# A change to a kernel

A Trainium2 kernel in raw Bass. Each change is traced through the code before it is run; then its result is given, and at the end why.

## The inputs

The reference program's inputs, by name, type and shape:

~~~text
x: float32 [4, 256, 256]
ctx_512: float32 [4, 256, 64]
mask_SxS2_bk1: bool [256, 256]
mask_BxS2_bf0: bool [4, 256]
L0_xattn_Wq: float32 [64, 64]
L0_xattn_bq: float32 [64]
L0_xattn_Wk: float32 [64, 64]
L0_xattn_bk: float32 [64]
L0_ffn_classifier_w: float32 [12, 256]
L0_ffn_e_score_correction_bias: float32 [12]
L0_ffn_gate_w: float32 [8, 128, 256]
L0_ffn_up_w: float32 [8, 128, 256]
L0_ffn_down_w: float32 [8, 256, 128]
L1_ffn_gate_w: float32 [256, 8]
L1_ffn_up_w: float32 [256, 1024]
L1_ffn_down_w: float32 [1024, 256]
L1_ffn_expert_weight: float32 [256, 256]
L1_ffn_ln_gamma: float32 [256]
L1_ffn_ln_beta: float32 [256]
L2_xattn_q_norm_w: float32 [256]
L2_xattn_k_norm_w: float32 [64]
L2_xattn_w_out: float32 [256, 256]
L2_ffn_Wgate: float32 [32, 256]
L2_ffn_Wg: float32 [32, 256, 128]
L2_ffn_Wu: float32 [32, 256, 128]
L2_ffn_Wd: float32 [32, 128, 256]
L3_ffn_gate_w: float32 [8, 256]
L3_ffn_expert_w: float32 [8, 256, 256]
L3_ffn_expert_b: float32 [8, 256]
~~~

## The kernel

This version passes the check below. Parts that the changes do not touch are left out, as marked.

~~~python
from contextlib import ExitStack
import numpy as np
import concourse.bass as bass
from concourse import mybir
F32 = mybir.dt.float32
F32R = mybir.dt.float32r
BF16 = mybir.dt.bfloat16
I32 = mybir.dt.int32
U8 = mybir.dt.uint8
U32 = mybir.dt.uint32
ALU = mybir.AluOpType
ACT = mybir.ActivationFunctionType
AX_X = mybir.AxisListType.X
P = 128
B, S, H = 4, 256, 256
TOK = B * S
TILES = TOK // P
HALF = TOK // 2
CTX = 64
EPS = 1e-5
ROOT_GUESS = float(0x5F3759DF)
MASKED = -3.0e38
TURN_BANKS = {"a": ((0, 2), (6, 7)), "f": ((0, 1), (2, 3)), "o": ((0, 1), (2, 3))}
SPREAD_BANK = 2
PROJECT_BANKS = (0, 1, 6, 7)
MAX_BANK = 0
ST_BANK = 2
OT_BANK, SUM_BANK = 6, 7
G_BANK, U_BANK, LOGIT_BANK = 4, 5, 7
ROUTED = (12, 8, 32, 8)
ROUTER_AT = (0, 12, 20, 52)
SENTINEL = -3.0e38
TAKEN = 3.0e38
class Chain:
    def __init__(self, eng, sem):
        self.eng, self.sem, self.n = eng, sem, 0
    def mark(self, ins):
        ins.then_inc(self.sem, 1)
        self.n += 1
    def join(self):
        self.eng.wait_ge(self.sem, self.n)
    def step(self, ins):
        self.mark(ins)
        self.join()
def product3(pe, out, parts, start, stop):
    ins = None
    for n, (Lh, Ll, Rh, Rl) in enumerate(parts):
        first, last = n == 0, n == len(parts) - 1
        pe.matmul(out, Lh, Rh, start=start and first, stop=False, skip_group_check=True)
        pe.matmul(out, Lh, Rl, start=False, stop=False, skip_group_check=True)
        ins = pe.matmul(out, Ll, Rh, start=False, stop=stop and last, skip_group_check=True)
    return ins
TURNS = ("f0", "a1", "f1", "a2", "o2", "f2", "a3", "f3")
def z_at(tag, n):
    return TILES * TURNS.index(tag) + n
def bank_at(tag, n):
    return 4 * TURNS.index(tag) + n
class Head:
    def __init__(self, D, causal, before, peer=None):
        self.D, self.causal = D, causal
        self.HJ = P // D
        self.KJ = self.HJ // 4
        self.R = 4 * D + 2
        self.scale = D ** -0.5
        self.steps = 2 * B
        self.units = self.steps * self.KJ
        self.chunks = 3 if causal else 4
        self.bufs = 4 if causal else 3
        self.tile = "c" if causal else "g"
        self.first = peer.first + peer.steps if peer else 0
        self.step0 = before.step0 + before.steps if before else 0
        self.unit0 = before.unit0 + before.units if before else 0
        self.chunk0 = before.chunk0 + before.units * before.chunks if before else 0
    def buf(self, n):
        return (self.first + n) % self.bufs
    def uses(self, n):
        return (self.first + n) // self.bufs + 1
    def q_sem(self, n):
        return f"a_{self.tile}q{self.buf(n)}"
    def k_sem(self, n):
        return f"a_{self.tile}k{self.buf(n)}"
    def m_sem(self, n):
        return f"a_{self.tile}m{self.buf(n)}"
def build(nc, a, out):
    ctx = ExitStack()
    with ctx:
        def sb(name, shape, dt=F32):
            return ctx.enter_context(nc.sbuf_tensor(name, list(shape), dt))
        sems = {}
        def sem(name):
            if name not in sems:
                sems[name] = ctx.enter_context(nc.semaphore(name))
            return sems[name]
        ps = ctx.enter_context(nc.psum_tensor("ps", [P, 8, 512], F32))
# ... lines 95 to 149 left out
        def pair_of(flat, at, rows=P, n=512):
            return flat[0:rows, at:at + 2 * n].rearrange("p (a b) -> p a b", a=2)
# ... lines 152 to 172 left out
        kst8 = nc.dram_tensor("kst8", [32, 8, TOK], F32).ap()
        kst16 = nc.dram_tensor("kst16", [64, 4, TOK], F32).ap()
        wsc = {L: nc.dram_tensor(f"wsc{L}", [ROUTED[L], TOK], F32).ap() for L in (0, 2)}
        def routers(L, j, parts=2):
            return router_s[:, j, 0:parts, ROUTER_AT[L]:ROUTER_AT[L] + ROUTED[L]]
# ... lines 178 to 180 left out
        NEXP = {0: 8, 1: 8, 2: 32}
        WCOLS = {0: 768, 1: 512, 2: 768}
        def units(hd):
            return range(hd.units + hd.KJ + 4)
        def stages(hd, s):
            return s, s - hd.KJ - 2, s - hd.KJ - 3, s - hd.KJ - 4
# ... lines 187 to 196 left out
        def b3(pair):
            return brow[:, pair // 2, (pair % 2) * 512:(pair % 2 + 1) * 512]
# ... lines 199 to 233 left out
            def experts(L):
                pk = a[f"experts{L}"]
                def raw_load(pair, eb):
                    sp.dma_start(raw[:, eb, 0:WCOLS[L]], pk[2 * pair + eb, :, :]).then_inc(sem(f"f{L}_raw{eb}"), 16)
                def row_load(pair, eb):
                    sp.dma_start(spread[:, eb, :].bitcast(F32), wsc[L][2 * pair + eb, :].partition_broadcast(P)
                                 ).then_inc(sem(f"f{L}_row{eb}"), 16)
                gated = L != 1
                if L == 0:
                    sp.wait_ge(sem("pads"), 1)
                if L > 0:
                    sp.wait_ge(sem(f"f{L-1}_split0"), NEXP[L - 1] // 2)
                    sp.wait_ge(sem(f"f{L-1}_split1"), NEXP[L - 1] // 2)
                raw_load(0, 0)
                raw_load(0, 1)
                if gated:
                    sp.wait_ge(sem(f"f{L}_wT"), 1)
                    sp.dma_start(wsc[L][:, :], wT[0:ROUTED[L], :]).then_inc(sem(f"f{L}_wsc"), 16)
                    sp.wait_ge(sem(f"f{L}_wsc"), 16)
                    row_load(0, 1)
                with sp.Fori(1, NEXP[L] // 2) as pair:
                    for eb in (0, 1):
                        sp.wait_ge(sem(f"f{L}_split{eb}"), pair)
                        raw_load(pair, eb)
                        if gated:
                            sp.wait_ge(sem(f"f{L}_hm"), pair * 4 + (2 * eb - 2))
                            row_load(pair, eb)
            def attention(L):
                hd = grouped[L]
                sp.wait_ge(sem("lo_ready"), bank_at(f"a{L}", 2))
                def step_load(n):
                    b, j = divmod(n, 2)
                    if n == 4:
                        sp.wait_ge(sem("lo_ready"), bank_at(f"a{L}", 4))
                    if n >= hd.bufs:
                        sp.wait_ge(sem("a_st1"), hd.unit0 + (n - hd.bufs + 1) * hd.KJ)
                    cols = slice(b * S, b * S + S)
                    for part, src in enumerate((zh, zl, zh, zl)):
                        sp.dma_start(stacked(hd, n, part * hd.D, (part + 1) * hd.D).bitcast(F32),
                                     src[:, j, cols].bitcast(F32)).then_inc(sem(hd.q_sem(n)), 16)
                for n in range(3):
                    step_load(n)
                for n in range(hd.steps):
                    sp.wait_ge(sem("a_mlo"), hd.step0 + n + 1)
                    for part in (0, 1):
                        row = 4 * hd.D + part
                        sp.dma_start(stacked(hd, n, row, row + 1).bitcast(F32),
                                     mT[0:2 * hd.HJ, n % 2, part, :].bitcast(F32)).then_inc(sem(hd.m_sem(n)), 16)
                    if 1 <= n < hd.steps - 2:
                        step_load(n + 2)
# ... lines 284 to 399 left out
            def experts(L):
                cols = WCOLS[L]
                n_pair = NEXP[L] // 2
                if L == 1:
                    pool.wait_ge(sem("k16_stored"), 64)
                if L > 0:
                    pool.wait_ge(sem(f"f{L-1}_down"), 2 * NEXP[L - 1])
                def split(pair, eb, peeled):
                    pool.wait_ge(sem(f"f{L}_raw{eb}"), 16 * (pair + 1))
                    if not peeled:
                        pool.wait_ge(sem(f"f{L}_down"), pair * 4 + (2 * eb - 2))
                    pool.tensor_tensor(wh[:, eb, 0:cols], raw[:, eb, 0:cols], one[:, :].broadcast_to([P, cols]),
                                       ALU.mult).then_inc(sem(f"f{L}_hi{eb}"), 1)
                    pool.wait_ge(sem(f"f{L}_hi{eb}"), pair + 1)
                    pool.tensor_tensor(wl[:, eb, 0:cols], raw[:, eb, 0:cols], wh[:, eb, 0:cols].bitcast(F32),
                                       ALU.subtract).then_inc(sem(f"f{L}_split{eb}"), 1)
                split(0, 0, True)
                split(0, 1, True)
                if L == 0:
                    tables()
                if L == 1:
                    rotation_tables()
                with pool.Fori(1, n_pair) as pair:
                    split(pair, 0, False)
                    split(pair, 1, False)
            def attention(L):
                hd, ks = grouped[L], (ks16 if grouped[L].causal else ks8)
                kst = kst16 if hd.causal else kst8
                pool.wait_ge(sem("lo_ready"), bank_at(f"a{L}", 2))
                if L == 1:
                    pool.wait_ge(sem("k8_stored"), 64)
                if L == 2:
                    pool.wait_ge(sem("k16_stored"), 64)
                def load(n):
                    b, j = divmod(n, 2)
                    if n >= hd.bufs:
                        pool.wait_ge(sem("a_st1"), hd.unit0 + (n - hd.bufs + 1) * hd.KJ)
                    pool.dma_start(ks[0:4 * hd.D, hd.buf(n), :].rearrange("r (k t) -> r k t", t=S).bitcast(F32),
                                   kst[:, j * hd.KJ:(j + 1) * hd.KJ, b * S:b * S + S]).then_inc(sem(hd.k_sem(n)), 16)
                    pool.dma_start(stacked(hd, n, 4 * hd.D, 4 * hd.D + 2).rearrange("r (h s) -> r h s", s=S).bitcast(F32),
                                   zeros[:, :, :].broadcast_to([2, hd.HJ, S])).then_inc(sem(hd.k_sem(n)), 16)
                def finish(n):
                    b, j = divmod(n, 2)
                    pool.wait_ge(sem("a_recip"), hd.step0 + n + 1)
                    v = att[:, n % 2, :, 0:hd.HJ * (hd.D + 1)].rearrange("p t (h d) -> p t h d", d=hd.D + 1)
                    r = attr[:, n % 2, :, 0:hd.HJ].rearrange("p t (h o) -> p t h o", o=1
                                                             ).broadcast_to([P, 2, hd.HJ, hd.D])
                    at = (slice(None), slice(2 * b, 2 * b + 2), slice(j * P, (j + 1) * P))
                    o = z[at] if hd.causal else attn[:, :, :]
                    pool.tensor_tensor(o.rearrange("p t (h d) -> p t h d", d=hd.D), v[:, :, :, 0:hd.D], r, ALU.mult
                                       ).then_inc(sem("z_ready" if hd.causal else "a_divided"), 1)
                    if not hd.causal:
                        done = n + 1 + (hd.steps if L == 3 else 0)
                        pool.wait_ge(sem("a_divided"), done)
                        pool.tensor_tensor(x[at], x[at], attn[:, :, :], ALU.add).then_inc(sem("a_done"), 1)
                        pool.wait_ge(sem("a_done"), done)
                for n in range(hd.bufs):
                    load(n)
                if L == 1:
                    keys()
                for n in range(hd.bufs, hd.steps):
                    load(n)
                    finish(n - hd.bufs)
                for n in range(hd.steps - hd.bufs, hd.steps):
                    finish(n)
            def queries():
                cut = "p (h d) -> p h d"
                for t in range(TILES):
                    pool.wait_ge(sem("a2_qn"), t + 1)
                    c.mark(pool.tensor_tensor(qsin[:, t, :].rearrange(cut, d=16)[:, :, 0:8],
                                       qn[:, t, :].rearrange(cut, d=16)[:, :, 8:16],
                                       rotation[:, 1, t % 2, :].rearrange(cut, d=16)[:, :, 0:8], ALU.mult))
                    pool.tensor_tensor(qsin[:, t, :].rearrange(cut, d=16)[:, :, 8:16],
                                       qn[:, t, :].rearrange(cut, d=16)[:, :, 0:8],
                                       rotation[:, 1, t % 2, :].rearrange(cut, d=16)[:, :, 8:16], ALU.mult
                                       ).then_inc(sem("a2_qs"), 1)
            experts(0)
            attention(1)
            experts(1)
            queries()
            attention(2)
            experts(2)
            attention(3)
            pool.wait_ge(sem("f2_down"), 2 * NEXP[2])
            for pair in range(4):
                eb = pair % 2
                pool.wait_ge(sem(f"f3_raw{eb}"), 16 * (pair // 2 + 1))
                if pair >= 2:
                    pool.wait_ge(sem("f3_y"), 8 * (pair - 1))
                pool.tensor_copy(wh[:, eb, :], raw[:, eb, :]).then_inc(sem(f"f3_hi{eb}"), 1)
                pool.wait_ge(sem(f"f3_hi{eb}"), pair // 2 + 1)
                pool.tensor_tensor(wl[:, eb, :], raw[:, eb, :], wh[:, eb, :].bitcast(F32),
                                   ALU.subtract).then_inc(sem(f"f3_split{eb}"), 1)
        @block.tensor
        def _(pe):
            def turn(tag, hf):
                pe.wait_ge(sem("z_ready"), z_at(tag, 4 * hf + 4))
                for j in (0, 1):
                    for q in range(4):
                        ins = pe.transpose(ps[:, TURN_BANKS[tag[0]][hf][j], q * P:(q + 1) * P],
                                           z[:, hf * 4 + q, j * P:(j + 1) * P], ident[:, :])
                    ins.then_inc(sem("turned"), 1)
            def attention0():
                pe.wait_ge(sem("l_ctxT"), 48)
                for m in (0, 1):
                    for hf in (0, 1):
                        pe.matmul(ps[0:CTX, 2 * m + hf, :], wqk[:, m, :], ctxT[:, hf * HALF:(hf + 1) * HALF],
                                  start=True, stop=True).then_inc(sem("a0_proj"), 1)
                pe.wait_ge(sem("a0_qk"), 4)
                for t in range(TILES):
                    b = t // 2
                    ins = pe.matmul(ps[:, 4 + t // 2, (t % 2) * S:(t % 2 + 1) * S], a0q[:, t * P:(t + 1) * P],
                                    a0k[:, b * S:(b + 1) * S], start=True, stop=True)
                    if t % 2:
                        ins.then_inc(sem("a0_scores"), 1)
            def logits(L, hf):
                pe.wait_ge(sem("lo_ready"), bank_at(f"f{L}", 2 * hf + 2))
                if L == 0:
                    pe.wait_ge(sem("router_split"), 1)
                E = ROUTED[L]
                for t in range(4 * hf, 4 * hf + 4):
                    tok = slice(t * P, (t + 1) * P)
                    o = ps[:, LOGIT_BANK, t * 2 * E:(t + 1) * 2 * E]
                    for j in (0, 1):
                        pe.matmul(o, zh[:, j, tok], routers(L, j), start=j == 0, stop=False, skip_group_check=True)
                        ins = pe.matmul(o[:, 0:E], zl[:, j, tok], routers(L, j, 1), start=False, stop=j == 1,
                                        skip_group_check=True)
                ins.then_inc(sem("logits"), 1)
            def experts(L):
                gated = L != 1
                n_pair = NEXP[L] // 2
                def up(eb, hf, bank, at, signal):
                    tok = slice(hf * HALF, (hf + 1) * HALF)
                    parts = [(wh[:, eb, at + k * P:at + (k + 1) * P], wl[:, eb, at + k * P:at + (k + 1) * P],
                              zh[:, k, tok], zl[:, k, tok]) for k in (0, 1)]
                    product3(pe, ps[:, bank, :], parts, True, True).then_inc(sem(signal), 1)
                def down(unit, eb, hf, first, last):
                    if L == 1 and first and hf == 0:
                        pe.wait_ge(sem("f1_moe_read"), 4)
                    pe.wait_ge(sem(f"f{L}_hl"), unit + 1)
                    at = WCOLS[L] - H
                    for hb in (0, 1):
                        cols = slice(at + hb * P, at + (hb + 1) * P)
                        ins = product3(pe, ps[:, 2 * hb + hf, :],
                                       [(wh[:, eb, cols], wl[:, eb, cols], hh[:, hf, :], hl[:, hf, :])], first, last)
                    ins.then_inc(sem(f"f{L}_down"), 1)
                def pair_units(pair, first, last):
                    for eb in (0, 1):
                        pe.wait_ge(sem(f"f{L}_split{eb}"), pair + 1)
                        for hf in (0, 1):
                            k = 2 * eb + hf
                            unit = pair * 4 + k
                            start = first and k == 0
                            if gated:
                                early = first and k < 2
# ... lines 555 to 589 left out
                def turn_weights(L):
                    E = ROUTED[L]
# ... lines 592 to 614 left out
            def attention(L):
                hd, ks = grouped[L], (ks16 if grouped[L].causal else ks8)
                D, KJ = hd.D, hd.KJ
# ... lines 618 to 626 left out
                def max_chunk(U, c):
                    n, k = divmod(U, KJ)
                    C = U * hd.chunks + c
                    if C >= 2:
                        pe.wait_ge(sem("a_max"), hd.chunk0 + C - 1)
                    out = ps[:, MAX_BANK + C % 2, :]
                    if not hd.causal:
                        st, hp = divmod(c, 2)
                        for i in (0, 1):
                            h = 4 * k + 2 * hp + i
                            ins = pe.matmul(out[:, i * S:(i + 1) * S], q_of(n, h, h + 1, st * P, st * P + P),
                                            k_of(n, k, 0, S), start=i == 0, stop=i == 1, skip_group_check=True)
                    elif c == 0:
                        for i in range(4):
                            h = 4 * k + i
                            pe.matmul(out[:, i * P:(i + 1) * P], q_of(n, h, h + 1, 0, P),
                                      k_of(n, k, 0, P), start=i == 0, stop=False, skip_group_check=True)
                        ins = pe.matmul(out, identb[:, :], mask_q[:, :], start=False, stop=True, skip_group_check=True)
                    else:
                        for i in (0, 1):
                            h = 4 * k + 2 * (c - 1) + i
                            pe.matmul(out[:, i * S:(i + 1) * S], q_of(n, h, h + 1, P, S),
                                      k_of(n, k, 0, S), start=i == 0, stop=False, skip_group_check=True)
                        ins = pe.matmul(out.rearrange("p (h t) -> p h t", t=S)[:, :, P:S], identb[:, :],
                                        mask_q[:, 0:S], start=False, stop=True, skip_group_check=True)
                    ins.then_inc(sem("a_rows"), 1)
# ... lines 653 to 672 left out
                def values(U):
                    n, k = divmod(U, KJ)
                    b, j = divmod(n, 2)
                    if U >= 2:
                        pe.wait_ge(sem("a_ot"), hd.unit0 + U - 1)
                    for tt in (0, 1):
                        pe.wait_ge(sem(f"a_e{tt}"), hd.unit0 + U + 1)
                        for h in range(4):
                            o = ps[32 * h:32 * h + 32, OT_BANK, U % 2 * S:U % 2 * S + S]
                            w = S
                            if hd.causal and tt == 1:
                                o, w = o[:, P:S], P
                            ins = pe.matmul(o, v[:, 2 * b + tt, j * KJ + k, :], e[:, U % 2, tt, h * w:(h + 1) * w],
                                            start=tt == 0, stop=tt == 1, skip_group_check=True)
                    ins.then_inc(sem("a_pv"), 1)
                def gather(U):
                    pe.wait_ge(sem("a_ot"), hd.unit0 + U + 1)
                    if U >= 1:
                        pe.wait_ge(sem("a_att"), hd.unit0 + U)
                    w = 4 * (D + 1)
                    for st in (0, 1):
                        ins = pe.matmul(ps[:, SUM_BANK, st * w:(st + 1) * w], ot[:, U % 2, st * P:st * P + P], sel[:, :],
                                        start=st == 0, stop=st == 1, skip_group_check=True)
                    ins.then_inc(sem("a_sum"), 1)
                def turn_max(n, gathered):
                    pe.wait_ge(sem("a_max"), hd.chunk0 + (n + 1) * KJ * hd.chunks)
                    if gathered:
                        pe.wait_ge(sem("a_att"), hd.unit0 + gathered)
                    pe.transpose(ps[0:2 * hd.HJ, SUM_BANK, 384:512],
                                 mx[:, n % 2, 0:2 * hd.HJ], ident[:, :]).then_inc(sem("a_mt"), 1)
                for s in units(hd):
                    mU, sU, vU, gU = stages(hd, s)
                    if mU < hd.units:
                        if mU % KJ == 0:
                            pe.wait_ge(sem(hd.q_sem(mU // KJ)), 64 * hd.uses(mU // KJ))
                            pe.wait_ge(sem(hd.k_sem(mU // KJ)), 32 * hd.uses(mU // KJ))
                        max_chunk(mU, 0)
                    if mU == KJ:
                        pe.wait_ge(sem("lo_ready"), bank_at(f"a{L}", 4))
                    if mU % KJ == 0 and 0 < mU <= hd.units:
                        turn_max(mU // KJ - 1, max(0, gU))
                    if 0 <= sU < hd.units:
                        if sU % KJ == 0:
                            pe.wait_ge(sem(hd.m_sem(sU // KJ)), 32 * hd.uses(sU // KJ))
                        scores(sU, 0)
                    if mU < hd.units:
                        max_chunk(mU, 1)
                    if 0 <= sU < hd.units:
                        scores(sU, 1)
                    if mU < hd.units:
                        max_chunk(mU, 2)
                    if 0 <= gU < hd.units:
                        pe.wait_ge(sem("a_mlo"), hd.step0 + min(mU // KJ, hd.steps))
                        gather(gU)
                    if mU < hd.units and hd.chunks == 4:
                        max_chunk(mU, 3)
                    if 0 <= vU < hd.units:
                        values(vU)
                    if s == 0:
                        turn(f"a{L}", 1)
                    tail = s - hd.units
                    if tail == 0:
                        pe.wait_ge(sem("a_max"), hd.chunk0 + hd.units * hd.chunks)
                    if L == 2:
                        if tail == 0:
                            turn("o2", 0)
                        if tail == 2:
                            project(0)
                        continue
                    if L == 1 and tail == 0:
                        turn_keys()
                    if tail == 3:
                        if L == 1:
                            pe.wait_ge(sem("k16_split"), 2)
                        turn(f"f{L}", 0)
            def attention_end(L):
                pe.wait_ge(sem("a_att"), grouped[L].unit0 + grouped[L].units)
            def turn_keys():
                pe.wait_ge(sem("kr_ready"), 2)
                for t in range(TILES):
                    ins = pe.transpose(ps[0:CTX, t // 4, (t % 4) * P:(t % 4 + 1) * P], kr[:, t, :], ident[:, :])
                ins.then_inc(sem("kr_turned"), 1)
            def project(hf):
                pe.wait_ge(sem("lo_ready"), bank_at("o2", 2 * hf + 2))
                for i in (2 * hf, 2 * hf + 1):
                    for t in (2 * i, 2 * i + 1):
                        tok = slice(t * P, (t + 1) * P)
                        parts = [(zh[:, j, tok], zl[:, j, tok], dense_h[:, 1, j, :], dense_l[:, 1, j, :])
                                 for j in (0, 1)]
                        ins = product3(pe, ps[:, PROJECT_BANKS[i], (t % 2) * H:(t % 2 + 1) * H], parts, True, True)
                    ins.then_inc(sem("o2_y"), 1)
            def experts3():
                for pair in range(4):
                    eb = pair % 2
                    pe.wait_ge(sem(f"f3_split{eb}"), pair // 2 + 1)
                    if pair == 0:
                        pe.wait_ge(sem("bias3_ready"), 32)
                    for t in range(TILES):
                        n = pair * TILES + t
                        if n >= 4:
                            pe.wait_ge(sem("f3_add"), n - 3)
                        tok = slice(t * P, (t + 1) * P)
                        o = ps[:, n % 4, :]
                        pe.matmul(o, ones2[:, :], b3(pair), start=True, stop=False, skip_group_check=True)
                        parts = [(zh[:, j, tok], zl[:, j, tok], wh[:, eb, j * 512:(j + 1) * 512],
                                  wl[:, eb, j * 512:(j + 1) * 512]) for j in (0, 1)]
                        product3(pe, o, parts, False, True).then_inc(sem("f3_y"), 1)
            attention0()
            pe.wait_ge(sem("l_ident"), 32)
            turn("f0", 0)
            logits(0, 0)
            turn("f0", 1)
            logits(0, 1)
            experts(0)
            turn("a1", 0)
            attention(1)
            attention_end(1)
            logits(1, 0)
            turn("f1", 1)
            logits(1, 1)
            experts(1)
            turn("a2", 0)
            attention(2)
            attention_end(2)
            turn("o2", 1)
            project(1)
            turn("f2", 0)
            logits(2, 0)
            turn("f2", 1)
            logits(2, 1)
            experts(2)
            turn("a3", 0)
            attention(3)
            attention_end(3)
            logits(3, 0)
            turn("f3", 1)
            logits(3, 1)
            experts3()
        @block.scalar
        def _(act):
            def split_hi(tag, hf):
                for j in (0, 1):
                    act.wait_ge(sem("turned"), bank_at(tag, 2 * hf + j + 1))
                    act.copy(zh[:, j, hf * HALF:(hf + 1) * HALF], ps[:, TURN_BANKS[tag[0]][hf][j], :]
                             ).then_inc(sem("hi_ready"), 1)
            def centre(src, dst, n, signal, D=None):
                act.wait_ge(sem("shift_ready"), n)
                for t in range(4, TILES):
                    o, i = dst[:, t, :], src[:, t, :]
                    if D:
                        o = o.rearrange("p (j d h) -> p j d h", j=2, d=D)
                        i = i.rearrange("p (j h d) -> p j d h", j=2, d=D)
                    act.activation(o, i, ACT.Identity, bias=shift[:, t - 4:t - 3], scale=rstd[:, t:t + 1]
                                   ).then_inc(sem(signal), 1)
            def attention0():
                act.wait_ge(sem("l_ctxT"), 48)
                for m, dst in ((0, a0q), (1, a0k)):
                    for hf in (0, 1):
                        act.wait_ge(sem("a0_proj"), 2 * m + hf + 1)
                        act.activation(dst[:, hf * HALF:(hf + 1) * HALF], ps[0:CTX, 2 * m + hf, :], ACT.Identity,
                                       bias=bqk[:, m:m + 1]).then_inc(sem("a0_qk"), 1)
                centre(x, z, 1, "a0_z")
                for t in range(TILES):
                    act.wait_ge(sem("a0_nmx"), t // 4 + 1)
                    act.activation(a0s[:, t, :], a0s[:, t, :], ACT.Exp, bias=nmx[:, t:t + 1],
                                   accum_out=rsum[:, t:t + 1]).then_inc(sem("a0_exp"), 1)
            def gate(L):
                if L != 1:
                    act.wait_ge(sem(f"f{L}_gd"), 1)
                    act.activation(gp[:, :, 0:ROUTED[L]], gp[:, :, 0:ROUTED[L]], ACT.Exp).then_inc(sem(f"f{L}_ge"), 1)
            def experts(L):
                gated = L != 1
                n_pair = NEXP[L] // 2
                def pair_units(pair, first):
                    for k in range(4):
                        hf = k % 2
                        unit = pair * 4 + k
                        early = first and k < 2
                        act.wait_ge(sem(f"f{L}_g" if gated else f"f{L}_u"), unit + 1)
                        if not early:
                            act.wait_ge(sem(f"f{L}_gu" if gated else f"f{L}_hm"), unit - 1)
                        act.activation(sg[:, hf, :], ps[:, G_BANK + 2 * hf if gated else G_BANK + hf, :],
                                       ACT.Silu if gated else ACT.Relu).then_inc(sem(f"f{L}_act"), 1)
                        if gated and first and k == 0:
# ... lines 857 to 873 left out
            def attention(L):
                hd = grouped[L]
                for s in units(hd):
                    mU, sU, vU, _ = stages(hd, s)
                    if mU % hd.KJ == 0 and 0 < mU <= hd.units:
                        n = mU // hd.KJ - 1
                        act.wait_ge(sem("a_mt"), hd.step0 + n + 1)
                        if n >= 2:
                            act.wait_ge(sem(hd.m_sem(n - 2)), 32 * hd.uses(n - 2))
                        act.copy(mT[0:2 * hd.HJ, n % 2, 0, :], ps[0:2 * hd.HJ, SUM_BANK, 384:512]
                                 ).then_inc(sem("a_mhi"), 1)
                    for tt in (0, 1):
                        if 0 <= sU < hd.units:
                            act.wait_ge(sem(f"a_st{tt}"), hd.unit0 + sU + 1)
                            if sU >= 2:
                                act.wait_ge(sem("a_pv"), hd.unit0 + sU - 1)
                            if hd.causal and tt == 1:
                                dst, src = e[:, sU % 2, 1, 0:512], ps[:, ST_BANK + 2, :]
                            else:
                                dst = e[:, sU % 2, tt, :].rearrange("p (a b) -> p a b", a=2)
                                src = ps[:, ST_BANK + 2 * tt:ST_BANK + 2 * tt + 2, :]
                            act.activation(dst, src, ACT.Exp, scale=hd.scale).then_inc(sem(f"a_e{tt}"), 1)
                    if 0 <= vU < hd.units:
                        act.wait_ge(sem("a_pv"), hd.unit0 + vU + 1)
                        if vU >= 2:
                            act.wait_ge(sem("a_sum"), hd.unit0 + vU - 1)
                        act.copy(ot[:, vU % 2, 0:S], ps[:, OT_BANK, vU % 2 * S:vU % 2 * S + S]
                                 ).then_inc(sem("a_ot"), 1)
                    tail = s - hd.units
                    if L == 2 and tail == 1:
                        split_hi("o2", 0)
                    if L == 1 and tail == 1:
                        act.wait_ge(sem("kr_turned"), 1)
                        act.copy(hi16.rearrange("p (a b) -> p a b", a=2), ps[0:CTX, 0:2, :]
                                 ).then_inc(sem("k16_split"), 1)
                    if L != 2 and tail == 3:
                        split_hi(f"f{L}", 0)
            attention0()
            split_hi("f0", 0)
            split_hi("f0", 1)
            gate(0)
            experts(0)
            split_hi("a1", 0)
            centre(x, z, 2, "z_ready", 8)
            split_hi("a1", 1)
            attention(1)
            split_hi("f1", 1)
            experts(1)
            centre(x, qn, 3, "a2_qn")
            split_hi("a2", 0)
            split_hi("a2", 1)
            attention(2)
            split_hi("o2", 1)
            split_hi("f2", 0)
            split_hi("f2", 1)
            gate(2)
            experts(2)
            split_hi("a3", 0)
            centre(x, z, 4, "z_ready", 8)
            split_hi("a3", 1)
            attention(3)
            split_hi("f3", 1)
            gate(3)
        @block.vector
        def _(dve):
            c = Chain(dve, sem("dve_step"))
            halves = (0, 1)
            def hand_over():
                dve.scalar_tensor_tensor(shift[:, :], mv[:, 4:8, 0], -1.0, rstd[:, 4:8], ALU.mult, ALU.mult
                                         ).then_inc(sem("shift_ready"), 1)
            def statistics(src, t0, t1):
                for t in range(t0, t1):
                    c.mark(dve.bn_stats(bst[:, t, :], src[:, t, :]))
                c.join()
                for t in range(t0, t1):
                    c.mark(dve.bn_aggr(mv[:, t, :], bst[:, t, :]))
                c.join()
            def roots(t0, t1, scale=1.0, add=EPS):
                tiles = slice(t0, t1)
                y, w, h = rstd[:, tiles], var[:, tiles], root[:, tiles]
                c.step(dve.tensor_scalar(w, mv[:, tiles, 1], scale, add, ALU.mult, ALU.add))
                c.step(dve.tensor_scalar(y.bitcast(I32), w.bitcast(I32), -0.5, ROOT_GUESS, ALU.mult, ALU.add))
                for _ in range(3):
                    c.step(dve.tensor_tensor(h, y, y, ALU.mult))
                    c.step(dve.scalar_tensor_tensor(h, h, -0.5, w, ALU.mult, ALU.mult))
                    c.step(dve.scalar_tensor_tensor(y, h, 1.5, y, ALU.add, ALU.mult))
            def centre(src, dst, t0, t1, signal, D=None):
                for t in range(t0, t1):
                    o, i = dst[:, t, :], src[:, t, :]
                    if D:
                        o = o.rearrange("p (j d h) -> p j d h", j=2, d=D)
                        i = i.rearrange("p (j h d) -> p j d h", j=2, d=D)
                    dve.tensor_scalar(o, i, mv[:, t, 0:1], rstd[:, t:t + 1],
                                      ALU.subtract, ALU.mult).then_inc(sem(signal), 1)
            def split_lo(tag, hf):
                for j in (0, 1):
                    tok = slice(hf * HALF, (hf + 1) * HALF)
                    dve.wait_ge(sem("hi_ready"), bank_at(tag, 2 * hf + j + 1))
                    dve.tensor_tensor(zl[:, j, tok], ps[:, TURN_BANKS[tag[0]][hf][j], :],
                                      zh[:, j, tok].bitcast(F32), ALU.subtract).then_inc(sem("lo_ready"), 1)
            def attention0():
                c.step(dve.memset(ones2f[:, :], 1.0))
                c.step(dve.tensor_copy(ones2[:, :], ones2f[:, :]))
                for hf in (0, 1):
                    dve.wait_ge(sem(f"l_x{hf}"), 16)
                    statistics(x, 4 * hf, 4 * hf + 4)
                roots(0, 8)
                centre(x, z, 0, 4, "a0_z")
                hand_over()
                dve.wait_ge(sem("l_mask"), 32)
                for b in range(B):
                    c.mark(dve.tensor_tensor(mask8[:, 2 * b:2 * b + 2, :].bitcast(U32), m1,
                                             m2[:, b:b + 1, :].broadcast_to([P, 2, S // 4]), ALU.bitwise_or))
                hidden = attn[:, :, :].rearrange("p a b -> p (a b)")
                c.mark(dve.memset(hidden, MASKED))
                for hf in (0, 1):
                    dve.wait_ge(sem("a0_z"), 4 * hf + 4)
                    tiles = slice(4 * hf, 4 * hf + 4)
                    for i in (2 * hf, 2 * hf + 1):
                        dve.wait_ge(sem("a0_scores"), i + 1)
                        c.mark(dve.scalar_tensor_tensor(a0s[:, 2 * i:2 * i + 2, :],
                                                        ps[:, 4 + i, :].rearrange("p (t s) -> p t s", s=S), CTX ** -0.5,
                                                        z[:, 2 * i:2 * i + 2, :], ALU.mult, ALU.mult))
                    c.join()
                    for t in range(4 * hf, 4 * hf + 4):
                        c.mark(dve.copy_predicated(a0s[:, t, :], mask8[:, t, :], hidden))
                    c.join()
                    c.step(dve.tensor_reduce(ga[:, tiles], a0s[:, tiles, :], AX_X, ALU.max))
                    dve.tensor_scalar(nmx[:, tiles], ga[:, tiles], -1.0, None, ALU.mult).then_inc(sem("a0_nmx"), 1)
            def weights0(hf):
                dve.wait_ge(sem("a0_exp"), 4 * hf + 4)
                c.step(dve.reciprocal(gb[:, 4 * hf:4 * hf + 4], rsum[:, 4 * hf:4 * hf + 4]))
                for t in range(4 * hf, 4 * hf + 4):
                    c.mark(dve.scalar_tensor_tensor(x[:, t, :], a0s[:, t, :], gb[:, t:t + 1], x[:, t, :],
                                                    ALU.mult, ALU.add))
                c.join()
            def choose(L, k, width):
                W = width + 8 - k
                for t in range(TILES):
                    c.mark(dve.max(g8[:, t, :], gs[:, t, 0:W]))
                c.join()
                if L == 3:
                    c.mark(dve.tensor_copy(ga[:, :], g8[:, :, 0]))
                c.step(dve.memset(g8[:, :, k:8], SENTINEL))
                for t in range(TILES):
                    c.mark(dve.match_replace(gr[:, t, 0:W], g8[:, t, :], gs[:, t, 0:W], TAKEN))
                c.join()
                c.step(dve.tensor_scalar(gr[:, :, 0:width], gr[:, :, 0:width], TAKEN, None, ALU.is_equal))
            def per_tile(v, n):
                return v[:, :].rearrange("p (t o) -> p t o", o=1).broadcast_to([P, TILES, n])
            def gate(L):
                E = ROUTED[L]
                dve.wait_ge(sem("logits"), 2 * L + 2)
# ... lines 1027 to 1120 left out
                base = z if L == 1 else x
                for i in (2 * hf, 2 * hf + 1):
                    dve.wait_ge(sem(f"f{L}_back"), i + 1)
                    o = base[:, 2 * i:2 * i + 2, :]
                    c.mark(dve.tensor_tensor(o, ps[:, 4 + i, :].rearrange("p (t d) -> p t d", d=H), o, ALU.add))
                c.join()
            def attention(L):
                hd = grouped[L]
                D, KJ, HJ, d1 = hd.D, hd.KJ, hd.HJ, hd.D + 1
                def maxima(U, ch):
                    n, k = divmod(U, KJ)
                    C = U * hd.chunks + ch
                    dve.wait_ge(sem("a_rows"), hd.chunk0 + C + 1)
                    if n >= 2 and U % KJ == 0 and ch == 0:
                        dve.wait_ge(sem("a_mt"), hd.step0 + n - 1)
                    bank = ps[:, MAX_BANK + C % 2, :]
                    if hd.causal:
                        w, st = (P, 0) if ch == 0 else (S, 1)
                        h0 = 4 * k + (0 if ch == 0 else 2 * (ch - 1))
                    else:
                        w, st, h0 = S, ch // 2, 4 * k + 2 * (ch % 2)
                    columns = mx[:, n % 2, 0:2 * HJ].rearrange("p (h st) -> p h st", st=2)
                    dve.tensor_reduce(columns[:, h0:h0 + 512 // w, st], bank.rearrange("p (h t) -> p h t", t=w),
                                      AX_X, ALU.max).then_inc(sem("a_max"), 1)
                def collect(U):
                    n, k = divmod(U, KJ)
                    if k == 0 and n >= 2:
                        if hd.causal:
                            dve.wait_ge(sem("z_ready"), z_at("o2", n - 1))
                        else:
                            dve.wait_ge(sem("a_divided"), n - 1 + (hd.steps if L == 3 else 0))
                    dve.wait_ge(sem("a_sum"), hd.unit0 + U + 1)
                    dve.tensor_copy(att[:, n % 2, :, k * 4 * d1:(k + 1) * 4 * d1],
                                    ps[:, SUM_BANK, 0:8 * d1].rearrange("p (t q) -> p t q", t=2)
                                    ).then_inc(sem("a_att"), 1)
                def invert(n):
                    dve.wait_ge(sem("a_att"), hd.unit0 + (n + 1) * KJ)
                    v = att[:, n % 2, :, 0:HJ * d1].rearrange("p t (h d) -> p t h d", d=d1)
                    dve.reciprocal(attr[:, n % 2, :, 0:HJ], v[:, :, :, D]).then_inc(sem("a_recip"), 1)
                for s in units(hd):
                    mU, _, _, gU = stages(hd, s)
                    tail = s - hd.units
                    if mU < hd.units:
                        maxima(mU, 0)
                    if mU % KJ == 0 and 0 < mU <= hd.units:
                        n = mU // KJ - 1
                        dve.wait_ge(sem("a_mhi"), hd.step0 + n + 1)
                        dve.tensor_tensor(mT[0:2 * HJ, n % 2, 1, :], ps[0:2 * HJ, SUM_BANK, 384:512],
                                          mT[0:2 * HJ, n % 2, 0, :].bitcast(F32), ALU.subtract
                                          ).then_inc(sem("a_mlo"), 1)
                    if mU < hd.units:
                        maxima(mU, 1)
                        maxima(mU, 2)
                    if 0 <= gU < hd.units:
                        collect(gU)
                    if mU < hd.units and hd.chunks == 4:
                        maxima(mU, 3)
                    if s == 1:
                        split_lo(f"a{L}", 1)
                    if 0 <= gU < hd.units and gU % KJ == KJ - 1:
                        invert(gU // KJ)
                    if L == 2:
                        if tail == 1:
                            split_lo("o2", 0)
                        if tail == 3:
                            project(0)
                            statistics(x, 0, 4)
                        if tail == 4:
                            roots(0, 4)
                        if tail == 5:
                            dve.wait_ge(sem("z_ready"), z_at("o2", TILES))
                            centre(x, z, 0, 4, "z_ready")
                        continue
                    if L == 1 and tail == 2:
                        dve.wait_ge(sem("k16_split"), 1)
                        dve.tensor_tensor(lo16.rearrange("p (a b) -> p a b", a=2), ps[0:CTX, 0:2, :],
                                          hi16.rearrange("p (a b) -> p a b", a=2).bitcast(F32), ALU.subtract
                                          ).then_inc(sem("k16_split"), 1)
                    before = hd.steps if L == 3 else 0
                    if tail == 0:
                        dve.wait_ge(sem("a_done"), before + 4)
                        statistics(x, 0, 4)
                    if tail == 1:
                        roots(0, 4)
                    if tail == 2:
                        centre(x, z, 0, 4, "z_ready")
                    if tail == 4:
                        split_lo(f"f{L}", 0)
                        dve.wait_ge(sem("a_done"), before + 6)
                        statistics(x, 4, 6)
                    if tail == 5:
                        roots(4, 6)
                    if tail == 6:
                        centre(x, z, 4, 6, "z_ready")
            def add_normalised(hf):
                for t in range(4 * hf, 4 * hf + 4):
                    c.mark(dve.scalar_tensor_tensor(z[:, t, :], z[:, t, :], mv[:, t, 0:1], gamma[:, :],
                                                    ALU.subtract, ALU.mult))
                c.join()
                if hf == 0:
                    dve.wait_ge(sem("beta_added"), 1)
                for t in range(4 * hf, 4 * hf + 4):
                    c.mark(dve.scalar_tensor_tensor(x[:, t, :], z[:, t, :], rstd[:, t:t + 1], x[:, t, :],
                                                    ALU.mult, ALU.add))
                c.join()
            def queries(hf):
                dve.wait_ge(sem("rotation_ready"), 6)
                dve.wait_ge(sem("a2_qn"), 4 * hf + 4)
                half = slice(4 * hf, 4 * hf + 4)
                by_tile = "p (b t) d -> p b t d"
                for st in (0, 1):
                    cb = rotation[:, 0, st:st + 1, :].broadcast_to([P, 2, H])
                    c.mark(dve.tensor_tensor(qc[:, half, :].rearrange(by_tile, t=2)[:, :, st],
                                             qn[:, half, :].rearrange(by_tile, t=2)[:, :, st], cb, ALU.mult))
                c.join()
            def add_rotated(hf):
                dve.wait_ge(sem("a2_qs"), 4 * hf + 4)
                for t in range(4 * hf, 4 * hf + 4):
                    order = "p (j h d) -> p j d h"
                    dve.tensor_tensor(z[:, t, :].rearrange("p (j d h) -> p j d h", j=2, d=16),
                                      qc[:, t, :].rearrange(order, j=2, d=16),
                                      qsin[:, t, :].rearrange(order, j=2, d=16), ALU.add
                                      ).then_inc(sem("z_ready"), 1)
            def project(hf):
                for i in (2 * hf, 2 * hf + 1):
                    dve.wait_ge(sem("o2_y"), i + 1)
                    o = x[:, 2 * i:2 * i + 2, :]
                    c.mark(dve.tensor_tensor(o, ps[:, PROJECT_BANKS[i], :].rearrange("p (t d) -> p t d", d=H), o,
                                             ALU.add))
                c.join()
# ... lines 1251 to 1260 left out
                                c.step(ins)
                            else:
                                ins.then_inc(sem("f3_add"), 1)
            attention0()
            for hf in halves:
                weights0(hf)
                statistics(x, 4 * hf, 4 * hf + 4)
            roots(0, 8)
            for hf in halves:
                centre(x, z, 4 * hf, 4 * hf + 4, "z_ready")
            for hf in halves:
                split_lo("f0", hf)
            gate(0)
            experts(0)
            def attention_input(L):
                sum_up(L - 1, 0)
                statistics(x, 0, 4)
                roots(0, 4)
                centre(x, z, 0, 4, "z_ready", 8)
                sum_up(L - 1, 1)
                split_lo(f"a{L}", 0)
                statistics(x, 4, 8)
                roots(4, 8)
                hand_over()
            def second_half(L):
                if L == 2:
                    statistics(x, 4, 8)
                    roots(4, 8)
                    centre(x, z, 4, 8, "z_ready")
                else:
                    dve.wait_ge(sem("a_done"), 16 if L == 3 else 8)
                    statistics(x, 6, 8)
                    roots(6, 8)
                    centre(x, z, 6, 8, "z_ready")
                split_lo(f"f{L}", 1)
                gate(L)
            attention_input(1)
            attention(1)
            second_half(1)
            experts(1)
            for hf in halves:
                sum_up(1, hf)
                statistics(z, 4 * hf, 4 * hf + 4)
            roots(0, 8)
            for hf in halves:
                add_normalised(hf)
                statistics(x, 4 * hf, 4 * hf + 4)
            roots(0, 8, 1.0 + EPS, EPS * EPS)
            centre(x, qn, 0, 4, "a2_qn")
            hand_over()
            queries(0)
            add_rotated(0)
            queries(1)
            split_lo("a2", 0)
            add_rotated(1)
            attention(2)
            split_lo("o2", 1)
            project(1)
            split_lo("f2", 0)
            second_half(2)
            experts(2)
            attention_input(3)
            attention(3)
            second_half(3)
            experts3()
def constants():
    i = np.arange(P)
    hide = np.where(i[None, :] > i[:, None], -1e30, 0.0).astype(np.float32)
    inv = 1.0 / 10000.0 ** (np.arange(0, 16, 2, dtype=np.float32) / 16)
    angle = np.outer(np.arange(S, dtype=np.float32), inv.astype(np.float32)).astype(np.float32)
    angle = np.concatenate([angle, angle], -1)
    cos, sin = np.cos(angle), np.sin(angle)
    sin[:, :8] *= -1.0
    turn = lambda v: np.ascontiguousarray(v.reshape(2, P, 16).transpose(1, 0, 2)).astype(np.float32)
    sel = {}
    for d in (8, 16):
        s = np.zeros((P, 4, d + 1), np.float32)
        for h in range(4):
            for r in range(d + 1):
                s[32 * h + r, h, r] = 1.0
        sel[d] = s.reshape(P, 4 * (d + 1))
    return {
        "ident": np.eye(P, dtype=np.float32), "hide": np.concatenate([hide, hide.T], axis=1),
        "cos": turn(cos), "sin": turn(sin), "sel8": sel[8], "sel16": sel[16],
    }
def kernel(**inp):
    import concourse.bacc as _bacc
    from concourse.bass_utils import run_bass_kernel_spmd as _run
    g = {k: np.asarray(v) for k, v in inp.items()}
    def rows(w):
        return w.reshape(2, P, -1).transpose(1, 0, 2)
    def packed(gate, up, down):
        flat = [w.reshape(-1, 2, P, P).transpose(0, 2, 1, 3).reshape(-1, P, 2 * P) for w in (gate, up) if w is not None]
        return np.concatenate(flat + [down], axis=2)
    by_kd = np.arange(CTX).reshape(8, 8).T.reshape(-1)
    arrays = dict(constants())
    arrays.update({
        "x": g["x"].reshape(TOK, H),
        "ctx": g["ctx_512"].reshape(TOK, CTX),
        "ctxP": g["ctx_512"].reshape(TOK, CTX).T[by_kd],
        "wqk": np.stack([g["L0_xattn_Wq"].T[by_kd], g["L0_xattn_Wk"].T[by_kd]], axis=1),
        "bqk": np.stack([g["L0_xattn_bq"], g["L0_xattn_bk"]], axis=1),
        "m1": np.ascontiguousarray(g["mask_SxS2_bk1"]).view(np.uint32),
        "m2": np.ascontiguousarray(g["mask_BxS2_bf0"]).view(np.uint32),
        "router": rows(np.concatenate([g["L0_ffn_classifier_w"].T, g["L1_ffn_gate_w"], g["L2_ffn_Wgate"].T,
                                       g["L3_ffn_gate_w"].T], axis=1)),
        "dense": np.stack([rows(g["L1_ffn_expert_weight"]), rows(g["L2_xattn_w_out"].T)], axis=1),
        "bias0": g["L0_ffn_e_score_correction_bias"],
        "bias3": g["L3_ffn_expert_b"],
        "gamma": g["L1_ffn_ln_gamma"], "beta": g["L1_ffn_ln_beta"],
        "qw": g["L2_xattn_q_norm_w"], "kw": g["L2_xattn_k_norm_w"],
        "experts0": packed(g["L0_ffn_gate_w"].transpose(0, 2, 1), g["L0_ffn_up_w"].transpose(0, 2, 1),
                           g["L0_ffn_down_w"].transpose(0, 2, 1)),
        "experts1": packed(None, g["L1_ffn_up_w"].reshape(H, 8, P).transpose(1, 0, 2),
                           g["L1_ffn_down_w"].reshape(8, P, H)),
        "experts2": packed(g["L2_ffn_Wg"], g["L2_ffn_Wu"], g["L2_ffn_Wd"]),
# ... lines 1377 to 1381 left out
    aps = {k[3:]: nc.dram_tensor(k, v.shape, mybir.dt.from_np(v.dtype), kind="ExternalInput").ap()
           for k, v in arrays.items()}
    out = nc.dram_tensor("out_x", (TOK, H), F32, kind="ExternalOutput").ap()
# ... lines 1385 to 1388 left out
~~~

## The check

Each version is built for the chip and then run in the instruction-level simulator with its race detector on. The run must end, and the outputs must be finite and agree with the reference within bounds. A version can fail by a data race, a semaphore race, a deadlock, NaN or inf, wrong values, a read of memory that it has not written, or a refusal by the build. The simulator fills memory that was never written with NaN and refuses most reads of bytes that still belong to an earlier tile.

## Change 1, to the kernel above

~~~diff
--- before.py
+++ after.py
@@ -492,9 +492,9 @@
                                    ALU.subtract).then_inc(sem(f"f3_split{eb}"), 1)
         @block.tensor
         def _(pe):
-            def turn(tag, hf):
+            def turn(tag, hf, tiles=(0, 1)):
                 pe.wait_ge(sem("z_ready"), z_at(tag, 4 * hf + 4))
-                for j in (0, 1):
+                for j in tiles:
                     for q in range(4):
                         ins = pe.transpose(ps[:, TURN_BANKS[tag[0]][hf][j], q * P:(q + 1) * P],
                                            z[:, hf * 4 + q, j * P:(j + 1) * P], ident[:, :])
@@ -728,8 +728,8 @@
                         max_chunk(mU, 3)
                     if 0 <= vU < hd.units:
                         values(vU)
-                    if s == 0:
-                        turn(f"a{L}", 1)
+                    if s < 2:
+                        turn(f"a{L}", 1, (s,))
                     tail = s - hd.units
                     if tail == 0:
                         pe.wait_ge(sem("a_max"), hd.chunk0 + hd.units * hd.chunks)
@@ -795,8 +795,8 @@
             attention(2)
             attention_end(2)
             turn("o2", 1)
+            turn("f2", 0)
             project(1)
-            turn("f2", 0)
             logits(2, 0)
             turn("f2", 1)
             logits(2, 1)
@@ -965,8 +965,8 @@
                         i = i.rearrange("p (j h d) -> p j d h", j=2, d=D)
                     dve.tensor_scalar(o, i, mv[:, t, 0:1], rstd[:, t:t + 1],
                                       ALU.subtract, ALU.mult).then_inc(sem(signal), 1)
-            def split_lo(tag, hf):
-                for j in (0, 1):
+            def split_lo(tag, hf, tiles=(0, 1)):
+                for j in tiles:
                     tok = slice(hf * HALF, (hf + 1) * HALF)
                     dve.wait_ge(sem("hi_ready"), bank_at(tag, 2 * hf + j + 1))
                     dve.tensor_tensor(zl[:, j, tok], ps[:, TURN_BANKS[tag[0]][hf][j], :],
@@ -1175,8 +1175,8 @@
                         collect(gU)
                     if mU < hd.units and hd.chunks == 4:
                         maxima(mU, 3)
-                    if s == 1:
-                        split_lo(f"a{L}", 1)
+                    if s < 2:
+                        split_lo(f"a{L}", 1, (s,))
                     if 0 <= gU < hd.units and gU % KJ == KJ - 1:
                         invert(gU // KJ)
                     if L == 2:
@@ -1315,8 +1315,8 @@
             add_rotated(1)
             attention(2)
             split_lo("o2", 1)
+            split_lo("f2", 0)
             project(1)
-            split_lo("f2", 0)
             second_half(2)
             experts(2)
             attention_input(3)
~~~

### Trace

1. The hunks, in order.
 - PE `turn` gains `tiles=(0, 1)` and loops `for j in tiles`. It touches `ps` turn banks, `z` reads and `turned`.
 - PE `attention`: `if s == 0: turn(f"a{L}", 1)` becomes `if s < 2: turn(f"a{L}", 1, (s,))`, so bank 6 is written at s=0 and bank 7 at s=1.
 - PE main: `turn("f2", 0)` moves ahead of `project(1)`. Banks 0, 1, then 6, 7; semaphores `z_ready`, `turned`, `lo_ready`, `o2_y`.
 - DVE `split_lo` gains `tiles`. It touches `zl`, `hi_ready` and `lo_ready`.
 - DVE `attention`: both tiles at s=1 become tile 0 at s=0 and tile 1 at s=1.
 - DVE main: `split_lo("f2", 0)` moves ahead of `project(1)`. Banks 0, 1, then 6, 7.

2. Default arguments. Callers such as `turn("f0", 0)` and `split_lo("f0", hf)` still get j = 0, 1. `ins` is bound by the inner q loop before each `then_inc`, so `turned` rises by one per tile as before. The counts in `bank_at(tag, 2 * hf + j + 1)` stay right because the index is j itself, not its position in `tiles`.

3. Does splitting the a-turn deadlock at s=0? ACT runs `split_hi(a, 1)` whole before its `attention(L)`, so it waits for `turned` at `bank_at(a,3)` and then `bank_at(a,4)`. PE gives the first at the end of s=0 and the second at the end of s=1. DVE at s=0 finishes `maxima(0, ...)`, then waits for `hi_ready` at `bank_at(a,3)`. All of PE's unit-0 chunks precede that turn, and chunk C=2 needs only `a_max` at chunk0+1, which DVE's first maximum gives. PE's `z_ready` wait is for `z_at(a, 8)`. Its producers are the ACT `centre` before attention for L=1 and 3, and `add_rotated(1)` before DVE's `attention(2)` for L=2. No cycle forms at s=0.

4. Does s=1 reach its turn? PE's chunks at s=1 need `a_max` values from U=0 and U=1. DVE produces U=0's maxima before its split of tile 0, and that split needs only the earlier turn. U=1's maxima follow on DVE as PE issues the chunks. PE then turns j=1 into bank 7, ACT copies it, and DVE's s=1 split meets `hi_ready` at `bank_at(a,4)`. The smallest KJ is 2 if a D of 16 is used (HJ = 8, KJ = 2); with D of 8, KJ = 4. At s = KJ PE waits for `lo_ready` at `bank_at(a,4)`. DVE gives that at s=1, before anything of s=2, so the wait is met.

5. Does bank 7 collide with `turn_max`, which uses `SUM_BANK` columns 384:512? The first `turn_max` comes at mU = KJ, after `if mU == KJ: pe.wait_ge(sem("lo_ready"), bank_at(f"a{L}", 4))`. That count means DVE has read bank 7 for j=1, and ACT read it earlier still. `values` and `gather` come at s ≥ KJ+3. The lines of `scores` are partly left out, but its results are read from ST_BANK 2 to 5. The wait at mU = KJ closes this one.

6. Do the readers of `zh`/`zl` half 1 see finished data? SP's `step_load(4)` takes b=2, columns 512 on, and waits for `lo_ready` at `bank_at(a,4)`. Loads 0 to 3 read half 0, covered by `bank_at(a,2)`. DVE still raises `lo_ready` in the order j=0, j=1 with no other producer, so the threshold keeps its meaning.

7. Could `z` tiles 4 to 7 be overwritten before the later turn at s=1? For L=2, Pool's `finish(0)` writes z tiles 0 and 1 after `a_recip`, which follows `gather` units at s ≥ KJ+4. Tiles 4 on are written from n=4. PE's s=1 turn precedes those gathers on the PE queue, and the chain of `a_att` and `a_recip` carries the order to Pool.

8. The f2 move: does PE's `turn("f2", 0)` deadlock? It waits for `z_ready` at `z_at("f2", 4)`. DVE's tail 5 exists, since the range reaches units + KJ + 3 = units + 5 for KJ = 2. There it runs `centre(x, z, 0, 4, "z_ready")`, before `split_lo("o2", 1)`. ACT order is `split_hi("o2", 1)`, `split_hi("f2", 0)`. DVE order is `split_lo("o2", 1)`, `split_lo("f2", 0)`, `project(1)`. PE order is `turn("o2", 1)`, `turn("f2", 0)`, `project(1)`. Each wait points backwards, so this runs.

9. Banks and halves under `turn("f2", 0)`. It writes banks 0 and 1, which `project(0)` filled. DVE read them at tail 3 and joined before the tail-5 `z_ready`, so they are free. ACT then overwrites `zh` half 0, whose reader `project(0)` precedes the turn on PE. The Trainium skill's page on TensorE says matmuls start and complete in program order, so `turned` covers those reads. `project(1)` reads tiles 4 to 7, half 1, untouched by f2 half 0.

10. What did the old order protect after `project(1)`? PE's `project(1)` writes `PROJECT_BANKS[2]` = 6 and `PROJECT_BANKS[3]` = 7, all 512 columns, and raises `o2_y` to 3 and 4. DVE's `project(1)` waits `o2_y` ≥ 4 and reads `ps[:, PROJECT_BANKS[i], :]`, bank 7. The next PE call is `logits(2, 0)`, with `LOGIT_BANK` = 7 and E = 32. It writes columns t*64 to (t+1)*64 for t = 0..3, that is 0 to 256 of bank 7. Its only wait for L=2 is `pe.wait_ge(sem("lo_ready"), bank_at(f"f{L}", 2 * hf + 2))`, here `bank_at("f2", 2)`.

11. Is that wait still later than DVE's read of bank 7? Before the change DVE ran `project(1)`, whose `c.join()` ends it, and only then `split_lo("f2", 0)`. So `lo_ready` at `bank_at("f2", 2)` implied that bank 7 had been read. Now the split comes first, so the count is reached while DVE has yet to wait on `o2_y`. No other semaphore stands between: the L == 0 `router_split` wait does not apply, and `project` on PE waits only for `lo_ready` at `bank_at("o2", 4)`.

12. Timing of the overlap. DVE can finish the f2 split while PE works through the 24 matmuls of `project(1)`. When the last raises `o2_y` to 4, PE may go straight to the first logits matmul in bank 7, with start=True, while DVE reads bank 7 into x tiles 6 and 7. The Trainium skill's page on PSUM says that TensorE writing and VectorE reading one bank and quadrant at once is a collision, which the hardware does not arbitrate. Even apart from timing, no wait orders the write after the read, so the missing edge exists on every schedule.

13. Weighing. The a-turn split, the renumbered tiles and the f2 turn itself are ordered by printed waits. The move of DVE's `split_lo("f2", 0)` removes the only edge from DVE's bank 7 read to `logits(2, 0)`. Wrong values in x tiles 6 and 7 could follow, but the race detector should meet the unordered pair first. The forecast is a data race on PSUM bank 7 between `logits(2, 0)` and DVE's `project(1)`.

Verdict before the run: it fails with a data race (chance of passing: 4 in 100).

### Result

The version failed with a data race.

~~~text
PsumBankConflict: PSUM bank conflict (core 0): DVE READ(ps) and the earlier PE WRITE(ps) both use PSUM bank 7, partitions 0-31, and nothing orders them: the earlier instruction is PE instruction #1958 and engine DVE is only synchronized with PE instructions through #1942.
Prior Instruction I-3447 :  PE Matmult out=[dt.float32@ps_set+3776:[[4096, 128], [1, 32]]] in=[dt.float32r@router_s_set+140:[[240, 128], [1, 32]], dt.float32r@zl_set+1408:[[2048, 128], [1, 128]]] start_tensor_calc=False stop_tensor_calc=True tile_size=(128, 128) tile_position=(0, 0)  update:S[logits]++1
Current Instruction I-7696 : DVE TensorTensor wait:S[o2_y]>=4 out=[dt.float32@x_set+1536:[[2048, 128], [1, 512]]] in=[dt.float32@ps_set+3584:[[4096, 128], [1, 512]], dt.float32@x_set+1536:[[2048, 128], [1, 512]]] op=AluOpType.add  update:S[dve_step]++1
~~~

## Trying a fix

Step 11 found it: I-3447, updating `logits`, is the last write of `logits(2, 0)` at ps+3776, bank 7; I-7696 is DVE's `project(1)` reading ps+3584. A repair must order these logits after that read; `z_ready` at `z_at("f2", 8)`, awaited by `turn("f2", 1)`, already does.

~~~diff
--- before.py
+++ after.py
@@ -798,6 +798,6 @@
             turn("f2", 0)
             project(1)
+            turn("f2", 1)
             logits(2, 0)
-            turn("f2", 1)
             logits(2, 1)
             experts(2)
~~~

DVE joins `project(1)` before `centre(x, z, 4, 8, "z_ready")`, so `turn("f2", 1)` holds PE until bank 7 is read. That centring needs no logits, and `gate` still waits for both halves, so no cycle forms. Banks 2 and 3 were freed by the wait inside `project(1)`. The new risk is `lo_ready` passing the first logits' count early, but those increments follow the counted ones on DVE. A pass is likely. Chance of passing: 93 in 100.

The patched version passed the check.

The pass confirms that the logits now follow DVE's read of bank 7; it was not run on a chip. The patch cures the fault but orders more than needed: `logits(2, 0)` now also follows the centring of tiles 4 to 7, giving up its overlap with that work. No hunk of the change is undone. "A repair must order these logits after that read" is too strong: separating the banks would also do.

## Why change 1 failed

The rule comes from the code and the message: a write into a PSUM bank needs an edge from another engine's earlier read of that bank in the same 32-partition quadrant. Before the change DVE's `project(1)`, ended by `c.join()`, stood ahead of `split_lo("f2", 0)`, so `lo_ready` carried that edge. On a chip (not run), x tile 6 could add logits, or the accesses could collide, which the Trainium skill's PSUM page says hardware does not arbitrate.

The trace in hindsight. Steps 10 and 11 decided it, and both hold. The result settles the engine pair and the bank of steps 12 and 13. Step 5 calls `scores` partly left out, though none of its body is printed.

To carry over. When a signalling instruction is moved ahead of a PSUM read on the same engine, check every wait on that semaphore for a write into the bank being read, since the count may have been the read's only ordering.
